# Attention pipeline deepened by one tick, and the per-pass step order rearranged across pass boundaries

A Trainium2 kernel in raw Bass, reviewed for correctness before it was run.

## The reference

~~~python
import numpy as np
import jax
import jax.numpy as jnp
def _softmax(x, axis=-1):
    return jax.nn.softmax(x, axis=axis)
def _gelu(x):
    return jax.nn.gelu(x, approximate=True)
def _silu(x):
    return jax.nn.silu(x)
def _sigmoid(x):
    return jax.nn.sigmoid(x)
def _layernorm(x, axis=-1, eps=1e-05):
    m = jnp.mean(x, axis=axis, keepdims=True)
    v = jnp.var(x, axis=axis, keepdims=True)
    return (x - m) / jnp.sqrt(v + eps)
def _scatter_add(tgt, idx, src, axis=0):
    return tgt.at[idx].add(src)
def _segment_sum(src, seg, n):
    return jax.ops.segment_sum(src, seg, n)
kernel_name = 'mk_adj_resnorm_d2_adj_r2_930bb2'
def setup_inputs(seed: int=0):
    np.random.seed(seed)
    _w = jnp.asarray
    def _rec_inputs():
        import jax
        import jax.numpy as jnp
        _gk = jax.random.key(seed)
        x = -0.0002422 + 1 * jax.random.normal(jax.random.fold_in(_gk, 1), (128, 128, 512), jnp.float32)
        _w = (1.0 + jnp.arange(128, dtype=jnp.float32)) ** (-0.5)
        _w = _w / _w.mean()
        _pij = jnp.clip(0.125 * _w[:, None] * _w[None, :], 0.0, 1.0)
        _a = jax.random.uniform(jax.random.fold_in(_gk, 2), (128, 128, 128)) < _pij
        adj = _a.astype(jnp.int32)
        return (x, adj)
    x, adj = _rec_inputs()
    def _L0_gnn_setup():
        import jax, jax.numpy as jnp
        import numpy as np
        IN_DIM = 512
        OUT_DIM = 512
        BATCH = 128
        NUM_OBJS = 100
        key = jax.random.key(seed)
        k1, k2, k3, k4, k5 = jax.random.split(key, 5)
        stdv = 1.0 / np.sqrt(OUT_DIM)
        feature = jax.random.normal(k1, (BATCH, NUM_OBJS, IN_DIM), dtype=jnp.float32)
        graph = jax.random.randint(k2, (BATCH, NUM_OBJS, NUM_OBJS), 0, 2, dtype=jnp.int32)
        weight = jax.random.uniform(k3, (IN_DIM, OUT_DIM), dtype=jnp.float32, minval=-stdv, maxval=stdv)
        wq = jax.random.uniform(k4, (IN_DIM, OUT_DIM), dtype=jnp.float32, minval=-stdv, maxval=stdv)
        wk = jax.random.uniform(k5, (IN_DIM, OUT_DIM), dtype=jnp.float32, minval=-stdv, maxval=stdv)
        return {'feature': feature, 'graph': graph, 'weight': weight, 'wq': wq, 'wk': wk}
    _L0_gnn_all = _L0_gnn_setup()
    _L0_gnn_in = {k: v for k, v in _L0_gnn_all.items() if k in ('weight', 'wq', 'wk')}
    del _L0_gnn_all
    def _L1_gnn_setup():
        import jax, jax.numpy as jnp
        import numpy as np
        import math
        D_MODEL = 512
        N_HEADS = 16
        D_HEAD = D_MODEL // N_HEADS
        B, S = (4, 1024)
        key = jax.random.key(seed)
        ks = jax.random.split(key, 10)
        x = jax.random.normal(ks[0], (B, S, D_MODEL), dtype=jnp.float32)
        mask = jax.random.randint(ks[1], (B, S, S), 0, 2, dtype=jnp.int32)
        eye = jnp.eye(S, dtype=jnp.int32)[None]
        mask = jnp.maximum(mask, eye)
        std = 1.0 / math.sqrt(D_MODEL)
        Wq = jax.random.normal(ks[2], (D_MODEL, D_MODEL), dtype=jnp.float32) * std
        Wk = jax.random.normal(ks[3], (D_MODEL, D_MODEL), dtype=jnp.float32) * std
        Wv = jax.random.normal(ks[4], (D_MODEL, D_MODEL), dtype=jnp.float32) * std
        Wo = jax.random.normal(ks[5], (D_MODEL, D_MODEL), dtype=jnp.float32) * std
        bq = jnp.zeros((D_MODEL,), dtype=jnp.float32)
        bk = jnp.zeros((D_MODEL,), dtype=jnp.float32)
        bv = jnp.zeros((D_MODEL,), dtype=jnp.float32)
        bo = jnp.zeros((D_MODEL,), dtype=jnp.float32)
        return {'x': x, 'mask': mask, 'Wq': Wq, 'bq': bq, 'Wk': Wk, 'bk': bk, 'Wv': Wv, 'bv': bv, 'Wo': Wo, 'bo': bo}
    _L1_gnn_all = _L1_gnn_setup()
    _L1_gnn_in = {k: v for k, v in _L1_gnn_all.items() if k in ('Wq', 'bq', 'Wk', 'bk', 'Wv', 'bv', 'Wo', 'bo')}
    del _L1_gnn_all
    return {'x': x, 'adj': adj, 'L0_gnn_weight': _L0_gnn_in['weight'], 'L0_gnn_wq': _L0_gnn_in['wq'], 'L0_gnn_wk': _L0_gnn_in['wk'], 'L1_gnn_Wq': _L1_gnn_in['Wq'], 'L1_gnn_bq': _L1_gnn_in['bq'], 'L1_gnn_Wk': _L1_gnn_in['Wk'], 'L1_gnn_bk': _L1_gnn_in['bk'], 'L1_gnn_Wv': _L1_gnn_in['Wv'], 'L1_gnn_bv': _L1_gnn_in['bv'], 'L1_gnn_Wo': _L1_gnn_in['Wo'], 'L1_gnn_bo': _L1_gnn_in['bo']}
def reference(x, adj, L0_gnn_weight, L0_gnn_wq, L0_gnn_wk, L1_gnn_Wq, L1_gnn_bq, L1_gnn_Wk, L1_gnn_bk, L1_gnn_Wv, L1_gnn_bv, L1_gnn_Wo, L1_gnn_bo):
    import jax
    import jax.numpy as jnp
    def _L0_gnn_ref(feature, graph, weight, wq, wk):
        import jax, jax.numpy as jnp
        import numpy as np
        IN_DIM = 512
        OUT_DIM = 512
        BATCH = 128
        NUM_OBJS = 100
        output = jnp.einsum('bni,io->bno', feature, weight)
        q = jnp.einsum('bni,io->bno', feature, wq)
        k = jnp.einsum('bni,io->bno', feature, wk)
        alpha = jnp.einsum('bno,bmo->bnm', q, k)
        alpha = jnp.maximum(alpha, 0.0) * (graph != 0).astype(alpha.dtype)
        alpha = jax.nn.softmax(alpha, axis=1)
        return jnp.einsum('bnm,bmo->bno', alpha, output)
    def _L1_gnn_ref(x, mask, Wq, bq, Wk, bk, Wv, bv, Wo, bo):
        import jax, jax.numpy as jnp
        import numpy as np
        import math
        D_MODEL = 512
        N_HEADS = 16
        D_HEAD = D_MODEL // N_HEADS
        B, S = (4, 1024)
        b, s, _ = x.shape
        scale = 1.0 / math.sqrt(D_HEAD)
        def heads(t):
            return t.reshape(b, s, N_HEADS, D_HEAD).transpose(0, 2, 1, 3)
        q = heads(x @ Wq + bq)
        k = heads(x @ Wk + bk)
        v = heads(x @ Wv + bv)
        scores = jnp.einsum('bhqd,bhkd->bhqk', q, k) * scale
        scores = jnp.where(mask[:, None] == 0, -jnp.inf, scores)
        attn = jax.nn.softmax(scores, axis=-1)
        out = jnp.einsum('bhqk,bhkd->bhqd', attn, v)
        out = out.transpose(0, 2, 1, 3).reshape(b, s, D_MODEL)
        return out @ Wo + bo
    x = _layernorm(x + _L0_gnn_ref(x, adj, L0_gnn_weight, L0_gnn_wq, L0_gnn_wk), axis=-1)
    x = _layernorm(x + _L1_gnn_ref(x, adj, L1_gnn_Wq, L1_gnn_bq, L1_gnn_Wk, L1_gnn_bk, L1_gnn_Wv, L1_gnn_bv, L1_gnn_Wo, L1_gnn_bo), axis=-1)
    return x
_drawn_inputs = setup_inputs
def setup_inputs(seed=0):
    import zlib
    import numpy as np
    out = dict(_drawn_inputs(seed))
    spreads = {'L1_gnn_bq': (0.0, 0.271),
     'L1_gnn_bk': (0.0, 0.8),
     'L1_gnn_bv': (0.0, 0.1),
     'L1_gnn_bo': (0.0, 0.1)}
    factors = {}
    for name, (base, spread) in spreads.items():
        noise = np.random.default_rng([zlib.crc32(name.encode()), seed]).standard_normal(out[name].shape)
        drawn = base * np.exp(spread * noise) if base else spread * noise
        out[name] = jnp.asarray(drawn.astype(out[name].dtype))
    for name, factor in factors.items():
        out[name] = (out[name] * factor).astype(out[name].dtype)
    return out
~~~

## The kernel before

This version passed the check below.

~~~python
from contextlib import ExitStack
import concourse.bass as bass
from concourse import mybir
F32 = mybir.dt.float32
F16 = mybir.dt.float16
I32 = mybir.dt.int32
ALU = mybir.AluOpType
ACT = mybir.ActivationFunctionType
AX_X = mybir.AxisListType.X
P = 128
EPS = 1e-5
HEADS = 16
DH = 32
GB = 4
KT = 4
D = KT * P
TOK = GB * P
QUADS = HEADS // 4
STEPS = GB * QUADS
X_SCALE = 8.0
W_SCALE = 32.0
PROJ = X_SCALE * W_SCALE
ALPHA_UNSCALE = 1.0 / (PROJ * X_SCALE)
P0_SCALE = 1024.0
P1_SCALE = 256.0
SCORE_UNSCALE = float(DH) ** -0.5 / (PROJ * PROJ)
MASKED = 1.0e30
SM_BUFS = 4
LATE = (2, 3)
LAST = GB - 1
def ticks(*of):
    out = []
    for s in of:
        if s < STEPS:
            out += [("S", s), ("exp", s)]
        if 0 <= s - 1 < STEPS:
            out.append(("pT", s - 1))
        if 0 <= s - 2 < STEPS:
            out.append(("PV", s - 2))
            if (s - 2) % QUADS == QUADS - 1:
                out.append(("o", (s - 2) // QUADS))
    return out
def pass_order():
    return (
        [("x_parts", n) for n in range(GB)] + [("xT", t) for t in range(3)] + [("adj01", 0), ("xT", 3), ("oT", LAST)]
        + [("adjT", 0), ("adjT", 1), *ticks(0), ("fin", LAST)]
        + [("t", 0), *ticks(1), ("norm1", LAST), ("residual1", LAST), ("t", 1), ("t", 2), *ticks(2), ("t", 3), *ticks(3)]
        + [("alpha", 0), ("alpha", 1), ("v", 2), ("p0", 0), *ticks(4), ("p0", 1), ("v", 3), ("mask_size", 0)]
        + [("z", t) for t in range(4)] + [*ticks(5), ("g", 0), ("oT", 0), ("g", 1), ("norm0", 0), *ticks(6), ("g", 2)]
        + [("norm0", 1), ("yT", 0), ("g", 3), ("norm0", 2), ("yT", 1), ("load_next", 0), *ticks(7), ("fin", 0), ("norm0", 3), ("yT", 2), *ticks(8)]
        + [("norm1", 0), ("yT", 3), *ticks(9), ("oT", 1), ("q", 0), ("fin", 1), ("k", 0), *ticks(10), ("norm1", 1), ("q", 1), *ticks(11), ("k", 1), ("q", 2), *ticks(12)]
        + [("k", 2), *ticks(13), ("oT", 2), ("q", 3), *ticks(14), ("k", 3), *ticks(15), ("stack", 0), ("mask", 0)]
        + [("fin", 2), *ticks(16), ("v", 0), ("norm1", 2), *ticks(17), ("v", 1)]
        + [("residual1", n) for n in range(LAST)]
    )
FRONT_STEPS = "x_parts xT adj01 adjT t alpha p0 mask_size z g norm0 yT q k stack mask load_next".split()
def age(what, k):
    if what == "v":
        return int(k in LATE)
    if what == "residual1":
        return int(k == LAST)
    if what in FRONT_STEPS:
        return 0
    return 1 + int(what in ("oT", "fin", "norm1") and k == LAST)
def order(lo, hi):
    return [step for step in pass_order() if lo <= age(*step) <= hi]
JOBS = [step for step in pass_order() if step[0] in ("xT", "adjT", "t", "alpha", "v", "z", "g", "yT", "q", "k")]
HI_JOBS = [step for step in JOBS if step[0] not in ("adjT", "alpha", "g")]
def count(group, per_group, k):
    reg, offset = group
    const = offset * per_group + k
    return const if reg is None else reg * per_group + const
def before(group, n):
    return (group[0], group[1] - n)
def is_at(group, n):
    return group[0] is None and group[1] == n
def graph_layers(nc, x, adj, w0, wq0, wk0, wq, bq, wk, bk, wv, bv, wo, bo, out):
    groups = x.shape[0] // GB
    x_d = x.rearrange("(g b) n d -> g b n d", b=GB)
    adj_d = adj.rearrange("(g b) n m -> g n b m", b=GB)
    out_d = out.rearrange("(g b) n d -> g b n d", b=GB)
    with ExitStack() as ctx:
        def sb(name, shape, dt=F32):
            return ctx.enter_context(nc.sbuf_tensor(name, shape, dt))
        def ps(name):
            return ctx.enter_context(nc.psum_tensor(name, [P, 512], F32))
        def sem(name):
            return ctx.enter_context(nc.semaphore(name))
        HI, LO = 0, 1
        W_A, W_0, W_Q, W_K, W_V, W_O = (sb(n, [P, 2, KT, D], F16) for n in ("W_A", "W_0", "W_Q", "W_K", "W_V", "W_O"))
        ident = sb("ident", [P, P])
        bqk = sb("bqk", [P, 2, KT])
        bvc = sb("bvc", [P, KT])
        bo_all = sb("bo_all", [P, D])
        mhalf = sb("mhalf", [P, 1])
        x_sb = sb("x_sb", [P, GB, D])
        adj_i = sb("adj_i", [P, GB, P], I32)
        adj01 = sb("adj01", [P, GB, P])
        adjT = sb("adjT", [P, GB, P])
        x_p = sb("x_p", [P, 2, GB, D], F16)
        xT = sb("xT", [P, 2, KT, TOK], F16)
        yT = sb("yT", [P, 2, KT, TOK], F16)
        bT = sb("bT", [P, 2, KT, TOK], F16)
        e0 = sb("e0", [P, GB, P])
        p0 = sb("p0", [P, 2, GB, P], F16)
        NMAX, NMAXU, SUM, INV, INVP = range(5)
        st0 = sb("st0", [P, 5, GB])
        y_sb = sb("y_sb", [P, GB, D])
        ln0 = sb("ln0", [P, GB, 10])
        qk = sb("qk", [P, 2, 2, KT, TOK], F16)
        keys = sb("keys", [P, 3, GB])
        maskb = sb("maskb", [P, GB, P])
        q_st = sb("q_st", [3 * DH, HEADS, TOK], F16)
        k_st = sb("k_st", [3 * DH, HEADS, TOK], F16)
        v_p = sb("v_p", [P, 2, GB, D], F16)
        yb = sb("yb", [P, GB, D])
        sm = sb("sm", [P, SM_BUFS, 4, P])
        nmax = sb("nmax", [P, SM_BUFS, 4])
        e1 = sb("e1", [P, 2, 4, P])
        esum = sb("esum", [P, 2, HEADS])
        einv = sb("einv", [P, HEADS])
        pT = sb("pT", [P, 2, 2, 4 * P], F16)
        o_sb = sb("o_sb", [P, D])
        oT = sb("oT", [P, 2, KT * P], F16)
        z_sb = sb("z_sb", [P, 2, D])
        ln1 = sb("ln1", [P, 2, 10])
        fbank = [ps(f"front{i}") for i in range(3)]
        s_bank, pt_bank, pv_bank, ot_bank, fin_bank = (ps(n) for n in ("s_bank", "pt_bank", "pv_bank", "ot_bank", "fin_bank"))
        w_loaded = [sem(f"w_loaded{n}") for n in range(6)]
        bias_loaded = sem("bias_loaded")
        ident_zero = sem("ident_zero")
        consts_ready = sem("consts_ready")
        turned = sem("turned")
        turned_q = sem("turned_q")
        turned_k = sem("turned_k")
        a_full = sem("a_full")
        w_hi = sem("w_hi")
        bv_ready = sem("bv_ready")
        bias_ready = sem("bias_ready")
        setup_done = sem("setup_done")
        x_loaded = sem("x_loaded")
        adj_loaded = sem("adj_loaded")
        f_full = sem("f_full")
        f_hi = sem("f_hi")
        f_free = sem("f_free")
        adj01_ready = sem("adj01_ready")
        xhi_ready = sem("xhi_ready")
        xlo_ready = sem("xlo_ready")
        a_max = sem("a_max")
        a_maxu = sem("a_maxu")
        a_exp = sem("a_exp")
        a_inv = sem("a_inv")
        a_invp = sem("a_invp")
        p0hi_ready = sem("p0hi_ready")
        p0_ready = sem("p0_ready")
        bn0 = sem("bn0")
        var0 = sem("var0")
        eps0 = sem("eps0")
        sum0 = sem("sum0")
        rstd0 = sem("rstd0")
        y_ready = sem("y_ready")
        keys_any = sem("keys_any")
        keys_inv = sem("keys_inv")
        keys_big = sem("keys_big")
        mask_ready = sem("mask_ready")
        stack_loaded = sem("stack_loaded")
        yb_ready = sem("yb_ready")
        s_full = sem("s_full")
        sm_ready = sem("sm_ready")
        nmax_ready = sem("nmax_ready")
        exp_done = sem("exp_done")
        pt_full = sem("pt_full")
        pthi_ready = sem("pthi_ready")
        pt_ready = sem("pt_ready")
        pv_done = sem("pv_done")
        einv_ready = sem("einv_ready")
        o_ready = sem("o_ready")
        ot_full = sem("ot_full")
        othi_ready = sem("othi_ready")
        ot_ready = sem("ot_ready")
        fin_full = sem("fin_full")
        z_ready = sem("z_ready")
        bn1 = sem("bn1")
        var1 = sem("var1")
        eps1 = sem("eps1")
        sum1 = sem("sum1")
        rstd1 = sem("rstd1")
        out_ready = sem("out_ready")
        out_stored = [sem(f"out_stored{n}") for n in range(2)]
        def wait(eng, s, value):
            if not (isinstance(value, int) and value <= 0):
                eng.wait_ge(s, value)
        def run_passes(eng, step):
            for p in (0, 1):
                for what, k in order(0, p):
                    step(what, k, (None, p - age(what, k)))
            with eng.Fori(2, groups) as i:
                for what, k in order(0, 2):
                    step(what, k, (i, -age(what, k)))
            for p in (0, 1):
                for what, k in order(1 + p, 2):
                    step(what, k, (None, groups + p - age(what, k)))
        def job_number(at, job, jobs=JOBS):
            n, late = jobs.index(job), jobs.index(("v", LATE[0]))
            if is_at(at, 0) and n < late:
                n += len(LATE)
            if is_at(at, groups):
                n -= late
            return count(at, len(jobs), n)
        def jobs_done(at, *job):
            return job_number(at, job) + 1
        def his_done(at, *job):
            return job_number(at, job, HI_JOBS) + 1
        def front_bank(at, *job):
            assert len(JOBS) % len(fbank) == 0
            place = (None, 0) if is_at(at, 0) else (None, groups) if is_at(at, groups) else (None, 1)
            return fbank[job_number(place, job) % len(fbank)]
        def v_pass(g, k):
            return before(g, -age("v", k))
        def raw(parts):
            return parts.bitcast(F32).rearrange("p (t o) -> p t o", t=KT)
        raw_q0 = y_sb[:, :, :]
        raw_k0 = yb[:, :, :]
        raw_w = [raw(t[:, :, :, :].rearrange("p a b c -> p (a b c)")) for t in (x_p, v_p, yT, bT)]
        raw_o = sm[:, :, :, :].rearrange("p a b c -> p a (b c)")
        raw_w.append(raw_o)
        q0T = raw(qk[:, 0, :, :, :].rearrange("p a b c -> p (a b c)"))
        k0T = raw(qk[:, 1, :, :, :].rearrange("p a b c -> p (a b c)"))
        split = [W_0, W_Q, W_K, W_V, W_O]
        setup_bank = fbank + [s_bank, pt_bank, pv_bank, ot_bank, fin_bank]
        bv_all = o_sb[:, :].rearrange("p (t n) -> p t n", t=KT)
        SETUP = 10
        block = ctx.enter_context(nc.Block())
        @block.sync
        def _(sp):
            for n, (dst, w) in enumerate([(raw_q0, wq0), (raw_k0, wk0)]):
                sp.dma_start(dst, w.rearrange("(t p) o -> p t o", p=P)).then_inc(w_loaded[0], 16)
            for n, w in enumerate([w0, wq, wk, wv, wo]):
                sp.dma_start(raw_w[n], w.rearrange("(t p) o -> p t o", p=P)).then_inc(w_loaded[n + 1], 16)
            for dst, b in [(bqk[:, 0, :], bq), (bqk[:, 1, :], bk), (bvc[:, :], bv)]:
                sp.dma_start(dst, b.rearrange("(t p) -> p t", p=P), allow_slow_non_contiguous=True).then_inc(bias_loaded, 16)
            sp.dma_start(bo_all[:, :], bo.rearrange("(a d) -> a d", a=1).to_broadcast([P, D])).then_inc(bias_loaded, 16)
            def load(g):
                if not is_at(g, 0):
                    sp.wait_ge(f_free, jobs_done(before(g, 1), "g", GB - 1))
                for b in range(GB):
                    src = x_d[g[1] if g[0] is None else g[0]]
                    sp.dma_start(x_sb[:, b, :], src[b, :, :]).then_inc(x_loaded, 16)
                wait(sp, adj01_ready, count(g, 1, 0))
                src = adj_d[g[1] if g[0] is None else g[0]]
                sp.dma_start(adj_i[:, :, :], src).then_inc(adj_loaded, 16)
            def stack(f):
                sp.wait_ge(f_free, jobs_done(f, "k", KT - 1))
                wait(sp, s_full, count(f, STEPS, 0))
                for dst, n, parts in ((q_st, 0, (HI, LO, HI)), (k_st, 1, (HI, HI, LO))):
                    for r in range(4):
                        for row, part in enumerate(parts):
                            sp.dma_start(dst[row * DH:(row + 1) * DH, r:HEADS:4, :],
                                         qk[r * DH:(r + 1) * DH, n, part, :, :]).then_inc(stack_loaded, 16)
            def store(b, g):
                sp.wait_ge(out_ready, count(g, GB, b + 1))
                dst = out_d[g[1]] if g[0] is None else out_d[g[0] + g[1]]
                sp.dma_start(dst[b, :, :], z_sb[:, b % 2, :]).then_inc(out_stored[b % 2], 16)
            steps = [w for w in pass_order() if w[0] in ("norm1", "stack", "load_next")]
            cut = steps.index(("load_next", 0))
            def run(these, at, ages=(0, 1, 2)):
                for what, k in these:
                    if age(what, k) in ages and what == "stack":
                        stack(at)
                    elif age(what, k) in ages:
                        store(k, before(at, age(what, k)))
            early, late = steps[:cut], steps[cut + 1:]
            load((None, 0))
            load((None, 1))
            run(late, (None, 0), (0,))
            run(early, (None, 1), (0, 1))
            with sp.Fori(2, groups) as i:
                load((i, 0))
                run(late, (i, -1), (0, 1))
                run(early, (i, 0))
            run(late, (None, groups - 1), (0, 1))
            run(early + late, (None, groups), (1, 2))
            run(early + late, (None, groups + 1), (2,))
            for n in range(2):
                sp.wait_ge(out_stored[n], 16 * groups * GB // 2)
        @block.tensor
        def _(pe):
            def split_product(bank, left, right, k, of, last_inc=None):
                for n, (a, b) in enumerate([(HI, HI), (HI, LO), (LO, HI)]):
                    mm = pe.matmul(bank, left(a), right(b), start=(k == 0 and n == 0), stop=(k == of - 1 and n == 2))
                return mm
            pe.wait_ge(consts_ready, 1)
            pe.wait_ge(w_loaded[0], 32)
            for n, w in enumerate((raw_q0, raw_k0)):
                for o in range(KT):
                    for t in range(KT):
                        mm = pe.transpose(setup_bank[4 * n + o][:, t * P:(t + 1) * P], w[:, t, o * P:(o + 1) * P], ident[:, :])
                    mm.then_inc(turned, 1)
            pe.wait_ge(turned_q, KT)
            pe.wait_ge(turned_k, KT)
            for t in range(KT):
                for o in range(KT):
                    mm = pe.matmul(setup_bank[t][:, :], q0T[:, o, t * P:(t + 1) * P], k0T[:, o, :], start=(o == 0), stop=(o == KT - 1))
                mm.then_inc(a_full, 1)
            pe.wait_ge(bv_ready, KT)
            pe.wait_ge(w_loaded[5], 16)
            for t in range(KT):
                mm = pe.matmul(setup_bank[KT][:, :], bv_all[:, t, :], raw_o[:, t, :], start=(t == 0), stop=(t == KT - 1))
            mm.then_inc(a_full, 1)
            pe.wait_ge(setup_done, SETUP)
            pe.sem_inc(f_full, len(LATE))
            def step(what, k, g):
                def bank_for(at):
                    wait(pe, f_free, jobs_done(at, what, k) - len(fbank))
                    return front_bank(at, what, k)
                if what == "xT":
                    if k == 0:
                        pe.wait_ge(x_loaded, count(g, 16 * GB, 16 * GB))
                    bank = bank_for(g)
                    for n in range(GB):
                        mm = pe.transpose(bank[:, n * P:(n + 1) * P], x_sb[:, n, k * P:(k + 1) * P], ident[:, :])
                    mm.then_inc(f_full, 1)
                elif what == "adjT":
                    if k == 0:
                        pe.wait_ge(adj01_ready, count(g, 1, 1))
                    bank = bank_for(g)
                    for n in range(2):
                        mm = pe.transpose(bank[:, n * P:(n + 1) * P], adj01[:, 2 * k + n, :], ident[:, :])
                    mm.then_inc(f_full, 1)
                elif what == "t":
                    if k == 0:
                        pe.wait_ge(f_free, jobs_done(g, "xT", KT - 1))
                    bank = bank_for(g)
                    for t in range(KT):
                        mm = split_product(bank[:, :], lambda p: W_A[:, p, t, k * P:(k + 1) * P], lambda p: xT[:, p, t, :], t, KT)
                    mm.then_inc(f_full, 1)
                elif what == "alpha":
                    if k == 0:
                        pe.wait_ge(f_free, jobs_done(g, "t", KT - 1))
                    bank = bank_for(g)
                    for n in range(2):
                        tok = slice((2 * k + n) * P, (2 * k + n + 1) * P)
                        for t in range(KT):
                            mm = split_product(bank[:, n * P:(n + 1) * P], lambda p: xT[:, p, t, tok], lambda p: bT[:, p, t, tok], t, KT)
                    mm.then_inc(f_full, 1)
                elif what == "z":
                    if k == 0:
                        pe.wait_ge(p0_ready, count(g, GB, GB))
                        pe.wait_ge(xlo_ready, count(g, GB, GB))
                    bank = bank_for(g)
                    for n in range(GB):
                        mm = split_product(bank[:, n * P:(n + 1) * P], lambda p: x_p[:, p, n, k * P:(k + 1) * P], lambda p: p0[:, p, n, :], 0, 1)
                    mm.then_inc(f_full, 1)
                elif what == "g":
                    if k == 0:
                        pe.wait_ge(f_free, jobs_done(g, "z", KT - 1))
                    bank = bank_for(g)
                    for t in range(KT):
                        mm = split_product(bank[:, :], lambda p: bT[:, p, t, k * P:(k + 1) * P], lambda p: W_0[:, p, t, :], t, KT)
                    mm.then_inc(f_full, 1)
                elif what == "yT":
                    pe.wait_ge(y_ready, count(g, GB, k + 1))
                    bank = bank_for(g)
                    for t in range(KT):
                        mm = pe.transpose(bank[:, t * P:(t + 1) * P], y_sb[:, k, t * P:(t + 1) * P], ident[:, :])
                    mm.then_inc(f_full, 1)
                elif what in ("q", "k"):
                    if what == "q" and k == 0:
                        pe.wait_ge(f_free, jobs_done(g, "yT", GB - 1))
                    bank = bank_for(g)
                    w = W_Q if what == "q" else W_K
                    for t in range(KT):
                        mm = split_product(bank[:, :], lambda p: w[:, p, t, k * P:(k + 1) * P], lambda p: yT[:, p, t, :], t, KT)
                    mm.then_inc(f_full, 1)
                elif what == "v":
                    bank = bank_for(v_pass(g, k))
                    for t in range(KT):
                        mm = split_product(bank[:, :], lambda p: yT[:, p, t, k * P:(k + 1) * P], lambda p: W_V[:, p, t, :], t, KT)
                    mm.then_inc(f_full, 1)
                elif what == "S":
                    n, quad = divmod(k, QUADS)
                    if k == 0:
                        pe.wait_ge(stack_loaded, count(g, 24 * 16, 24 * 16))
                    wait(pe, sm_ready, count(g, STEPS, k))
                    for h in range(4):
                        head = 4 * quad + h
                        mm = pe.matmul(s_bank[:, h * P:(h + 1) * P], q_st[:, head, n * P:(n + 1) * P],
                                       k_st[:, head, n * P:(n + 1) * P], start=True, stop=True)
                    mm.then_inc(s_full, 1)
                elif what == "pT":
                    pe.wait_ge(exp_done, count(g, 4 * STEPS, 4 * (k + 1)))
                    wait(pe, pt_ready, count(g, STEPS, k))
                    for h in range(4):
                        mm = pe.transpose(pt_bank[:, h * P:(h + 1) * P], e1[:, k % 2, h, :], ident[:, :])
                    mm.then_inc(pt_full, 1)
                elif what == "PV":
                    n, quad = divmod(k, QUADS)
                    if k == 0:
                        pe.wait_ge(f_free, jobs_done(g, "v", LATE[0] - 1))
                    if k == LATE[0] * QUADS:
                        pe.wait_ge(f_free, jobs_done(v_pass(g, LAST), "v", LAST))
                    if quad == 0:
                        wait(pe, o_ready, count(g, GB, n))
                    pe.wait_ge(pt_ready, count(g, STEPS, k + 1))
                    for h in range(4):
                        cols = slice((4 * quad + h) * DH, (4 * quad + h + 1) * DH)
                        mm = split_product(pv_bank[:, cols], lambda p: pT[:, k % 2, p, h * P:(h + 1) * P], lambda p: v_p[:, p, n, cols], 0, 1)
                    mm.then_inc(pv_done, 1)
                elif what == "oT":
                    pe.wait_ge(o_ready, count(g, GB, k + 1))
                    wait(pe, ot_ready, count(g, GB, k))
                    for t in range(KT):
                        mm = pe.transpose(ot_bank[:, t * P:(t + 1) * P], o_sb[:, t * P:(t + 1) * P], ident[:, :])
                    mm.then_inc(ot_full, 1)
                elif what == "fin":
                    pe.wait_ge(ot_ready, count(g, GB, k + 1))
                    wait(pe, z_ready, count(g, GB, k))
                    for t in range(KT):
                        mm = split_product(fin_bank[:, :], lambda p: oT[:, p, t * P:(t + 1) * P], lambda p: W_O[:, p, t, :], t, KT)
                    mm.then_inc(fin_full, 1)
            run_passes(pe, step)
        @block.scalar
        def _(act):
            for o in range(KT):
                act.wait_ge(turned, KT + o + 1)
                act.activation(k0T[:, o, :], setup_bank[KT + o][:, :], ACT.Copy).then_inc(turned_k, 1)
            for n, w in enumerate(split):
                act.wait_ge(w_loaded[n + 1], 16)
                act.activation(w[:, HI, :, :], raw_w[n], ACT.Copy, scale=W_SCALE).then_inc(w_hi, 1)
            for t in range(KT):
                act.wait_ge(a_full, t + 1)
                act.activation(W_A[:, HI, t, :], setup_bank[t][:, :], ACT.Copy, scale=W_SCALE).then_inc(w_hi, 1)
            act.wait_ge(setup_done, SETUP)
            act.wait_ge(bias_ready, 1)
            act.sem_inc(f_hi, len(LATE))
            def step(what, k, g):
                def front_hi(dst, scale=1.0, bias=None, at=g):
                    act.wait_ge(f_full, jobs_done(at, what, k))
                    src = front_bank(at, what, k)[:, :]
                    if len(dst.shape) == 3:
                        src = src.rearrange("p (t n) -> p t n", t=KT)
                    if bias is None:
                        i = act.activation(dst, src, ACT.Copy, scale=scale)
                    else:
                        i = act.activation(dst, src, ACT.Identity, bias=bias, scale=scale)
                    i.then_inc(f_hi, 1)
                if what == "x_parts":
                    if k == 0:
                        act.wait_ge(x_loaded, count(g, 16 * GB, 16 * GB))
                        if not is_at(g, 0):
                            act.wait_ge(f_full, jobs_done(before(g, 1), "z", KT - 1))
                    act.activation(x_p[:, HI, k, :], x_sb[:, k, :], ACT.Copy).then_inc(xhi_ready, 1)
                elif what == "xT":
                    front_hi(xT[:, HI, k, :], X_SCALE)
                elif what == "t":
                    front_hi(bT[:, HI, k, :])
                elif what == "alpha":
                    act.wait_ge(a_maxu, count(g, 2, k + 1))
                    for n in (2 * k, 2 * k + 1):
                        act.activation(e0[:, n, :], e0[:, n, :], ACT.Exp, bias=st0[:, NMAXU, n:n + 1],
                                       scale=ALPHA_UNSCALE, accum_out=st0[:, SUM, n:n + 1]).then_inc(a_exp, 1)
                elif what == "p0":
                    act.wait_ge(a_invp, count(g, 2, k + 1))
                    for n in (2 * k, 2 * k + 1):
                        act.activation(p0[:, HI, n, :], e0[:, n, :], ACT.Copy, scale=st0[:, INVP, n:n + 1]).then_inc(p0hi_ready, 1)
                elif what == "z":
                    front_hi(bT[:, HI, k, :], X_SCALE / P0_SCALE)
                elif what == "yT":
                    front_hi(yT[:, HI, :, k * P:(k + 1) * P], X_SCALE)
                elif what in ("q", "k"):
                    if what == "q" and k == 0:
                        wait(act, stack_loaded, count(g, 24 * 16, 0))
                    n = int(what == "k")
                    front_hi(qk[:, n, HI, k, :], bias=bqk[:, n, k:k + 1])
                elif what == "v":
                    front_hi(v_p[:, HI, k, :], at=v_pass(g, k))
                elif what == "exp":
                    n, quad = divmod(k, QUADS)
                    act.wait_ge(nmax_ready, count(g, STEPS, k + 1))
                    wait(act, pt_full, count(g, STEPS, max(k - 1, 0)))
                    if quad == 0:
                        wait(act, einv_ready, count(g, GB, max(n - 1, 0)))
                    for h in range(4):
                        head = 4 * quad + h
                        act.activation(e1[:, k % 2, h, :], sm[:, k % SM_BUFS, h, :], ACT.Exp,
                                       bias=nmax[:, k % SM_BUFS, h:h + 1],
                                       accum_out=esum[:, n % 2, head:head + 1]).then_inc(exp_done, 1)
                elif what == "pT":
                    act.wait_ge(pt_full, count(g, STEPS, k + 1))
                    wait(act, pv_done, count(g, STEPS, max(k - 1, 0)))
                    act.activation(pT[:, k % 2, HI, :], pt_bank[:, :], ACT.Copy, scale=P1_SCALE).then_inc(pthi_ready, 1)
                elif what == "oT":
                    act.wait_ge(ot_full, count(g, GB, k + 1))
                    act.activation(oT[:, HI, :], ot_bank[:, :], ACT.Copy).then_inc(othi_ready, 1)
            run_passes(act, step)
        @block.vector
        def _(dve):
            def lo_part(dst, src, scale, hi):
                return dve.scalar_tensor_tensor(out=dst, in0=src, scalar=scale, in1=hi, op0=ALU.mult, op1=ALU.subtract)
            def two(parts):
                return parts.rearrange("p a b -> p (a b)")
            for o in range(KT):
                dve.wait_ge(turned, o + 1)
                dve.tensor_copy(q0T[:, o, :], setup_bank[o][:, :]).then_inc(turned_q, 1)
            dve.wait_ge(bias_loaded, 64)
            dve.wait_ge(consts_ready, 1)
            dve.tensor_scalar(bqk[:, :, :], bqk[:, :, :], PROJ, None, ALU.mult).then_inc(bias_ready, 1)
            for t in range(KT):
                dve.tensor_scalar(bv_all[:, t, :], ident[:, :], 0.0, bvc[:, t:t + 1], ALU.mult, ALU.add).then_inc(bv_ready, 1)
            for n, w in enumerate(split):
                dve.wait_ge(w_hi, n + 1)
                lo_part(two(w[:, LO, :, :]), two(raw_w[n]), W_SCALE, two(w[:, HI, :, :])).then_inc(setup_done, 1)
            for t in range(KT):
                dve.wait_ge(w_hi, len(split) + t + 1)
                lo_part(W_A[:, LO, t, :], setup_bank[t][:, :], W_SCALE, W_A[:, HI, t, :]).then_inc(setup_done, 1)
            dve.wait_ge(a_full, KT + 1)
            dve.tensor_tensor(bo_all[:, :], setup_bank[KT][:, :], bo_all[:, :], ALU.add).then_inc(setup_done, 1)
            dve.wait_ge(setup_done, SETUP)
            dve.sem_inc(f_free, len(LATE))
            def step(what, k, g):
                def front_lo(dst, hi, scale=1.0, at=g):
                    dve.wait_ge(f_hi, his_done(at, what, k))
                    lo_part(dst, front_bank(at, what, k)[:, :], scale, hi).then_inc(f_free, 1)
                if what == "adj01":
                    dve.wait_ge(adj_loaded, count(g, 16, 16))
                    wait(dve, mask_ready, count(g, GB, 0))
                    dve.tensor_scalar(adj01[:, :, :], adj_i[:, :, :], 0, None, ALU.not_equal).then_inc(adj01_ready, 1)
                elif what == "xT":
                    front_lo(xT[:, LO, k, :], xT[:, HI, k, :], X_SCALE)
                elif what == "adjT":
                    dve.wait_ge(f_full, jobs_done(g, what, k))
                    dve.tensor_copy(adjT[:, 2 * k:2 * k + 2, :].rearrange("p a b -> p (a b)"),
                                    front_bank(g, what, k)[:, 0:2 * P]).then_inc(f_free, 1)
                elif what == "t":
                    front_lo(bT[:, LO, k, :], bT[:, HI, k, :])
                elif what == "alpha":
                    pair = slice(2 * k, 2 * k + 2)
                    dve.wait_ge(f_full, jobs_done(g, what, k))
                    dve.wait_ge(f_free, jobs_done(g, "adjT", 1))
                    dve.scalar_tensor_tensor(out=two(e0[:, pair, :]), in0=front_bank(g, what, k)[:, 0:2 * P], scalar=0.0,
                                             in1=two(adjT[:, pair, :]), op0=ALU.max, op1=ALU.mult).then_inc(f_free, 1)
                    dve.wait_ge(f_free, jobs_done(g, what, k))
                    dve.tensor_reduce(st0[:, NMAX, pair], e0[:, pair, :], AX_X, ALU.max, negate=True).then_inc(a_max, 1)
                    dve.wait_ge(a_max, count(g, 2, k + 1))
                    dve.tensor_scalar(st0[:, NMAXU, pair], st0[:, NMAX, pair], ALPHA_UNSCALE, None, ALU.mult).then_inc(a_maxu, 1)
                elif what == "p0":
                    pair = slice(2 * k, 2 * k + 2)
                    dve.wait_ge(a_exp, count(g, GB, 2 * k + 2))
                    dve.reciprocal(st0[:, INV, pair], st0[:, SUM, pair]).then_inc(a_inv, 1)
                    dve.wait_ge(a_inv, count(g, 2, k + 1))
                    dve.tensor_scalar(st0[:, INVP, pair], st0[:, INV, pair], P0_SCALE, None, ALU.mult).then_inc(a_invp, 1)
                    dve.wait_ge(a_invp, count(g, 2, k + 1))
                    for n in (2 * k, 2 * k + 1):
                        dve.wait_ge(p0hi_ready, count(g, GB, n + 1))
                        lo_part(p0[:, LO, n, :], e0[:, n, :], st0[:, INVP, n:n + 1], p0[:, HI, n, :]).then_inc(p0_ready, 1)
                elif what == "mask_size":
                    dve.wait_ge(adj01_ready, count(g, 1, 1))
                    dve.tensor_reduce(keys[:, 0, :], adj01[:, :, :], AX_X, ALU.max).then_inc(keys_any, 1)
                    dve.wait_ge(keys_any, count(g, 1, 1))
                    dve.reciprocal(keys[:, 1, :], keys[:, 0, :]).then_inc(keys_inv, 1)
                    dve.wait_ge(keys_inv, count(g, 1, 1))
                    dve.scalar_tensor_tensor(out=keys[:, 2, :], in0=keys[:, 0, :], scalar=MASKED, in1=keys[:, 1, :],
                                             op0=ALU.mult, op1=ALU.mult).then_inc(keys_big, 1)
                elif what == "mask":
                    dve.wait_ge(keys_big, count(g, 1, 1))
                    wait(dve, sm_ready, count(g, STEPS, 0))
                    for n in range(GB):
                        dve.tensor_scalar(maskb[:, n, :], adj01[:, n, :], 1.0, keys[:, 2, n:n + 1],
                                          ALU.subtract, ALU.mult).then_inc(mask_ready, 1)
                elif what == "z":
                    front_lo(bT[:, LO, k, :], bT[:, HI, k, :], X_SCALE / P0_SCALE)
                elif what == "g":
                    dve.wait_ge(f_full, jobs_done(g, what, k))
                    wait(dve, yb_ready, count(g, GB, k + 1 - GB))
                    dve.scalar_tensor_tensor(out=y_sb[:, k, :], in0=front_bank(g, what, k)[:, :], scalar=1.0 / PROJ,
                                             in1=x_sb[:, k, :], op0=ALU.mult, op1=ALU.add).then_inc(f_free, 1)
                    dve.wait_ge(f_free, jobs_done(g, what, k))
                    dve.bn_stats(ln0[:, k, 0:6], y_sb[:, k, :]).then_inc(bn0, 1)
                    dve.wait_ge(bn0, count(g, GB, k + 1))
                    dve.memset(ln0[:, k, 8:9], EPS).then_inc(eps0, 1)
                    dve.bn_aggr(ln0[:, k, 6:8], ln0[:, k, 0:6]).then_inc(var0, 1)
                elif what == "norm0":
                    dve.wait_ge(rstd0, count(g, GB, k + 1))
                    dve.tensor_scalar(y_sb[:, k, :], y_sb[:, k, :], ln0[:, k, 6:7], ln0[:, k, 9:10],
                                      ALU.subtract, ALU.mult).then_inc(y_ready, 1)
                elif what == "yT":
                    dve.wait_ge(f_hi, his_done(g, what, k))
                    tok = slice(k * P, (k + 1) * P)
                    lo_part(yT[:, LO, :, tok], front_bank(g, what, k)[:, :].rearrange("p (t n) -> p t n", t=KT), X_SCALE,
                            yT[:, HI, :, tok]).then_inc(f_free, 1)
                elif what in ("q", "k"):
                    n = int(what == "k")
                    dve.wait_ge(f_hi, his_done(g, what, k))
                    dve.scalar_tensor_tensor(out=qk[:, n, LO, k, :], in0=front_bank(g, what, k)[:, :],
                                             scalar=bqk[:, n, k:k + 1], in1=qk[:, n, HI, k, :],
                                             op0=ALU.add, op1=ALU.subtract).then_inc(f_free, 1)
                elif what == "v":
                    front_lo(v_p[:, LO, k, :], v_p[:, HI, k, :], at=v_pass(g, k))
                elif what == "S":
                    n, quad = divmod(k, QUADS)
                    if k == 0:
                        dve.wait_ge(mask_ready, count(g, GB, GB))
                    dve.wait_ge(s_full, count(g, STEPS, k + 1))
                    wait(dve, exp_done, count(g, 4 * STEPS, max(4 * (k + 1 - SM_BUFS), 0)))
                    dve.scalar_tensor_tensor(out=sm[:, k % SM_BUFS, :, :], in0=s_bank[:, :].rearrange("p (h m) -> p h m", h=4),
                                             scalar=SCORE_UNSCALE, in1=maskb[:, n, :].unsqueeze(1).to_broadcast([P, 4, P]),
                                             op0=ALU.mult, op1=ALU.add).then_inc(sm_ready, 1)
                    dve.wait_ge(sm_ready, count(g, STEPS, k + 1))
                    dve.tensor_reduce(nmax[:, k % SM_BUFS, :], sm[:, k % SM_BUFS, :, :], AX_X, ALU.max, negate=True).then_inc(nmax_ready, 1)
                elif what == "pT":
                    dve.wait_ge(pthi_ready, count(g, STEPS, k + 1))
                    lo_part(pT[:, k % 2, LO, :], pt_bank[:, :], P1_SCALE, pT[:, k % 2, HI, :]).then_inc(pt_ready, 1)
                elif what == "o":
                    dve.wait_ge(exp_done, count(g, 4 * STEPS, HEADS * (k + 1)))
                    dve.reciprocal(einv[:, :], esum[:, k % 2, :]).then_inc(einv_ready, 1)
                    dve.wait_ge(einv_ready, count(g, GB, k + 1))
                    dve.wait_ge(pv_done, count(g, STEPS, QUADS * (k + 1)))
                    wait(dve, ot_full, count(g, GB, k))
                    dve.scalar_tensor_tensor(out=o_sb[:, :].rearrange("p (h d) -> p h d", h=HEADS),
                                             in0=pv_bank[:, :].rearrange("p (h d) -> p h d", h=HEADS),
                                             scalar=X_SCALE / (P1_SCALE * PROJ),
                                             in1=einv[:, :].unsqueeze(2).to_broadcast([P, HEADS, DH]),
                                             op0=ALU.mult, op1=ALU.mult).then_inc(o_ready, 1)
                elif what == "oT":
                    dve.wait_ge(othi_ready, count(g, GB, k + 1))
                    lo_part(oT[:, LO, :], ot_bank[:, :], 1.0, oT[:, HI, :]).then_inc(ot_ready, 1)
                elif what == "fin":
                    dve.wait_ge(fin_full, count(g, GB, k + 1))
                    dve.wait_ge(yb_ready, count(g, GB, k + 1))
                    wait(dve, out_stored[k % 2], count(g, 32, 16 * (k // 2)))
                    dve.scalar_tensor_tensor(out=z_sb[:, k % 2, :], in0=fin_bank[:, :], scalar=1.0 / PROJ,
                                             in1=yb[:, k, :], op0=ALU.mult, op1=ALU.add).then_inc(z_ready, 1)
                    dve.wait_ge(z_ready, count(g, GB, k + 1))
                    dve.bn_stats(ln1[:, k % 2, 0:6], z_sb[:, k % 2, :]).then_inc(bn1, 1)
                    dve.wait_ge(bn1, count(g, GB, k + 1))
                    dve.memset(ln1[:, k % 2, 8:9], EPS).then_inc(eps1, 1)
                    dve.bn_aggr(ln1[:, k % 2, 6:8], ln1[:, k % 2, 0:6]).then_inc(var1, 1)
                elif what == "norm1":
                    dve.wait_ge(rstd1, count(g, GB, k + 1))
                    dve.tensor_scalar(z_sb[:, k % 2, :], z_sb[:, k % 2, :], ln1[:, k % 2, 6:7], ln1[:, k % 2, 9:10],
                                      ALU.subtract, ALU.mult).then_inc(out_ready, 1)
            run_passes(dve, step)
        @block.gpsimd
        def _(pool):
            pool.memset(ident[:, :], 0.0).then_inc(ident_zero, 1)
            pool.memset(mhalf[:, :], -0.5).then_inc(ident_zero, 1)
            pool.wait_ge(ident_zero, 2)
            pool.affine_select(out=ident[:, :], in_=ident[:, :], compare_op=ALU.not_equal, fill=1.0,
                               base=0, pattern=[[-1, P]], channel_multiplier=1).then_inc(consts_ready, 1)
            pool.wait_ge(setup_done, SETUP)
            def step(what, k, g):
                def inverse_std(ln, eps_set, var_ready, eps_added, done, value):
                    pool.wait_ge(eps_set, value)
                    pool.wait_ge(var_ready, value)
                    pool.tensor_tensor(ln[:, 8:9], ln[:, 7:8], ln[:, 8:9], ALU.add).then_inc(eps_added, 1)
                    pool.wait_ge(eps_added, value)
                    pool.tensor_tensor(ln[:, 9:10], ln[:, 8:9], mhalf[:, :], ALU.pow).then_inc(done, 1)
                if what == "x_parts":
                    pool.wait_ge(xhi_ready, count(g, GB, k + 1))
                    pool.tensor_tensor(x_p[:, LO, k, :], x_sb[:, k, :], x_p[:, HI, k, :], ALU.subtract).then_inc(xlo_ready, 1)
                elif what == "g":
                    inverse_std(ln0[:, k, :], eps0, var0, sum0, rstd0, count(g, GB, k + 1))
                elif what == "fin":
                    inverse_std(ln1[:, k % 2, :], eps1, var1, sum1, rstd1, count(g, GB, k + 1))
                elif what == "residual1":
                    pool.wait_ge(y_ready, count(g, GB, k + 1))
                    wait(pool, z_ready, count(g, GB, k + 1 - GB))
                    pool.tensor_tensor(yb[:, k, :], y_sb[:, k, :], bo_all[:, :], ALU.add).then_inc(yb_ready, 1)
            run_passes(pool, step)
_INS = ["x", "adj", "L0_gnn_weight", "L0_gnn_wq", "L0_gnn_wk", "L1_gnn_Wq", "L1_gnn_bq", "L1_gnn_Wk", "L1_gnn_bk",
        "L1_gnn_Wv", "L1_gnn_bv", "L1_gnn_Wo", "L1_gnn_bo"]
def build(nc, shapes):
    args = [nc.dram_tensor(f"in_{n}", shapes[n][0], shapes[n][1], kind="ExternalInput").ap() for n in _INS]
    args.append(nc.dram_tensor("out_x", shapes["x"][0], F32, kind="ExternalOutput").ap())
    graph_layers(nc, *args)
def kernel(**inputs):
    import numpy as _np
    import concourse.bacc as _bacc
    from concourse.bass_utils import run_bass_kernel_spmd as _run
    arrays = {n: _np.ascontiguousarray(inputs[n]) for n in _INS}
    nc = _bacc.Bacc("TRN2", target_bir_lowering=False, num_devices=1)
    build(nc, {n: (a.shape, mybir.dt.from_np(a.dtype)) for n, a in arrays.items()})
    r = _run(nc, [{f"in_{n}": a for n, a in arrays.items()}], core_ids=[0])
    return r.results[0]["out_x"]
~~~

## The change

The change gives each softmax step more slack. Within a tick the transpose now trails the scores by two steps and the value product by three, so the tensor engine does not wait on a fresh exponential. The last two ticks of a group spill into the start of the next pass, and `age` marks `pT` 15, `PV` 14 and 15, and `o` 3 as two passes old. The front-end jobs, among them `("v", 2)`, `("v", 3)` and `x_parts`, are spread between the ticks to keep all engines fed.

~~~diff
--- before.py
+++ after.py
@@ -27,42 +27,46 @@
 MASKED = 1.0e30
 SM_BUFS = 4
 LATE = (2, 3)
 LAST = GB - 1
-def ticks(*of):
+def tick(s):
     out = []
-    for s in of:
-        if s < STEPS:
-            out += [("S", s), ("exp", s)]
-        if 0 <= s - 1 < STEPS:
-            out.append(("pT", s - 1))
-        if 0 <= s - 2 < STEPS:
-            out.append(("PV", s - 2))
-            if (s - 2) % QUADS == QUADS - 1:
-                out.append(("o", (s - 2) // QUADS))
+    if s < STEPS:
+        out.append(("S", s))
+    if 0 <= s - 2 < STEPS:
+        out.append(("pT", s - 2))
+    if s < STEPS:
+        out.append(("exp", s))
+    if 0 <= s - 3 < STEPS:
+        out.append(("PV", s - 3))
+        if (s - 3) % QUADS == QUADS - 1:
+            out.append(("o", (s - 3) // QUADS))
     return out
 def pass_order():
-    return (
-        [("x_parts", n) for n in range(GB)] + [("xT", t) for t in range(3)] + [("adj01", 0), ("xT", 3), ("oT", LAST)]
-        + [("adjT", 0), ("adjT", 1), *ticks(0), ("fin", LAST)]
-        + [("t", 0), *ticks(1), ("norm1", LAST), ("residual1", LAST), ("t", 1), ("t", 2), *ticks(2), ("t", 3), *ticks(3)]
-        + [("alpha", 0), ("alpha", 1), ("v", 2), ("p0", 0), *ticks(4), ("p0", 1), ("v", 3), ("mask_size", 0)]
-        + [("z", t) for t in range(4)] + [*ticks(5), ("g", 0), ("oT", 0), ("g", 1), ("norm0", 0), *ticks(6), ("g", 2)]
-        + [("norm0", 1), ("yT", 0), ("g", 3), ("norm0", 2), ("yT", 1), ("load_next", 0), *ticks(7), ("fin", 0), ("norm0", 3), ("yT", 2), *ticks(8)]
-        + [("norm1", 0), ("yT", 3), *ticks(9), ("oT", 1), ("q", 0), ("fin", 1), ("k", 0), *ticks(10), ("norm1", 1), ("q", 1), *ticks(11), ("k", 1), ("q", 2), *ticks(12)]
-        + [("k", 2), *ticks(13), ("oT", 2), ("q", 3), *ticks(14), ("k", 3), *ticks(15), ("stack", 0), ("mask", 0)]
-        + [("fin", 2), *ticks(16), ("v", 0), ("norm1", 2), *ticks(17), ("v", 1)]
-        + [("residual1", n) for n in range(LAST)]
-    )
+    return [
+        ("xT", 0), ("xT", 1), ("xT", 2), *tick(STEPS + 1), ("v", 2), ("adj01", 0), ("xT", 3), *tick(STEPS + 2),
+        ("adjT", 0), ("adjT", 1), *tick(0),
+        ("t", 0), ("oT", 3), ("x_parts", 0), *tick(1), ("t", 1), ("x_parts", 1), ("t", 2), ("x_parts", 2), *tick(2),
+        ("t", 3), ("x_parts", 3), *tick(3),
+        ("alpha", 0), ("alpha", 1), ("p0", 0), ("p0", 1), ("fin", 3), *tick(4), ("v", 3), ("mask_size", 0),
+        ("z", 0), ("z", 1), ("z", 2), ("z", 3), ("norm1", 3), ("residual1", 3), *tick(5),
+        ("g", 0), ("g", 1), ("norm0", 0), *tick(6), ("yT", 0), ("g", 2), ("norm0", 1), ("oT", 0), ("yT", 1), ("g", 3),
+        ("norm0", 2), ("load_next", 0), *tick(7), ("yT", 2), ("fin", 0), ("norm0", 3), ("yT", 3), *tick(8),
+        ("q", 0), ("norm1", 0), ("k", 0), *tick(9), ("q", 1), ("k", 1), *tick(10), ("q", 2), ("oT", 1), ("k", 2), *tick(11),
+        ("fin", 1), ("q", 3), *tick(12), ("norm1", 1), ("k", 3), *tick(13),
+        ("v", 0), *tick(14), ("v", 1), ("oT", 2), *tick(15), ("stack", 0), ("mask", 0), ("fin", 2), *tick(STEPS), ("norm1", 2),
+        ("residual1", 0), ("residual1", 1), ("residual1", 2),
+    ]
 FRONT_STEPS = "x_parts xT adj01 adjT t alpha p0 mask_size z g norm0 yT q k stack mask load_next".split()
 def age(what, k):
     if what == "v":
         return int(k in LATE)
     if what == "residual1":
         return int(k == LAST)
     if what in FRONT_STEPS:
         return 0
-    return 1 + int(what in ("oT", "fin", "norm1") and k == LAST)
+    late = k == LAST if what in ("o", "oT", "fin", "norm1") else (what, k) in tick(STEPS + 1) + tick(STEPS + 2)
+    return 1 + int(late)
 def order(lo, hi):
     return [step for step in pass_order() if lo <= age(*step) <= hi]
 JOBS = [step for step in pass_order() if step[0] in ("xT", "adjT", "t", "alpha", "v", "z", "g", "yT", "q", "k")]
 HI_JOBS = [step for step in JOBS if step[0] not in ("adjT", "alpha", "g")]
~~~

## The check

The check is the build for the chip, then a run in the instruction-level simulator with its race detector on. The run must end, and the outputs must be finite and agree with the reference within bounds. The ways it can end:

A. it passes
B. a data race: two accesses to the same memory (SBUF, PSUM or DRAM) that nothing orders, a PSUM bank conflict among them
C. a semaphore race: a wait that different increments can meet, or an increment or clear that is not ordered with a wait and can change what the wait sees
D. deadlock or hang: instructions wait on each other for ever, whether the build finds the cycle, the simulator stops, or the run times out
E. NaN or inf turns up in an output or on the way
F. wrong values: finite, but they differ from the reference by more than the check allows
G. a read of memory that was never written or still holds another tile's data, or an access out of bounds
H. the build refuses the kernel: no space, an operand or instruction that the hardware rules do not allow, or a check of the builder such as low-precision accumulation
I. the chip stops the program with an error

## The review, before the run

**Least trusted place: front-bank job numbering in the first and last passes.** `job_number` is unchanged, but the list it indexes is new. `JOBS` is now xT0 0, xT1 1, xT2 2, v2 3, xT3 4, adjT 5–6, t 7–10, alpha 11–12, v3 13, z 14–17, and so on to v1 35. There are 36 jobs, so the assert on `len(JOBS) % len(fbank)` holds.

Pass 0 skips v2 and v3. To compensate, `pe.sem_inc(f_full, len(LATE))` and its twins on `f_hi` and `f_free` start the counters at 2. `if is_at(at, 0) and n < late: n += len(LATE)` then shifts the jobs ahead of v2. This is exact only when v2 and v3 are neighbours in `JOBS`, as they were before (12 and 13). Now nine jobs lie between them. Each needs a shift of 1 and gets 0.

**Pass 0 worked out:**
- xT0, xT1 and xT2 get numbers 2, 3 and 4, in banks 2, 0 and 1. `f_full` reads 5 after xT2.
- xT3 has index 4, which is not below `late` = 3, so its number is 4 and its bank is `fbank[1]`, the bank of xT2.
- PE's `bank_for` waits for `f_free >= 5 - 3 = 2`. The initial increment already meets this, so PE writes xT3 into bank 1 straight behind xT2.
- ACT's read of xT2 waits only for `f_full >= 5`, and DVE's read only for `f_hi >= 5`. Nothing orders either read before the xT3 transposes.
- ACT's wait for xT3 is also `f_full >= 5`, met by xT2's increment, so ACT may read before xT3 is written.
- DVE's `his_done` for xT3 is also 5, one too low, so `xT[:, HI, 3, :]` may be read before ACT writes it.

PE writes and ACT/DVE reads therefore share one PSUM bank and all its partitions with no ordering. The Trainium skill's PSUM page describes such same-bank, same-quadrant overlap as a collision that hardware does not arbitrate. The waits for adjT, t and alpha are also one short. Numbers are correct again from z0 on.

**Last pass.** `if is_at(at, groups): n -= late` makes v2 number 0 but v3 number 10, where it should be 1. With 32 groups, PE's v3 waits for `f_free >= 1152 + 11 - 3 = 1160`, while only 1153 can arrive. That is a certain hang, but 32 passes after the first conflict.

**Checked and safe:**
- Steady-state passes run all 36 jobs in list order, so numbers and banks agree.
- `e1`: `exp(k)` waits for `pt_full` of step k-2. `pT(s-2)` precedes `exp(s)` on PE and ACT, so there is no cycle.
- `sm`, four slots: S(k) waits for `exp_done` of k-4.
- `pT` slots: ACT waits for `pv_done` of k-2, and PE issues `PV(s-4)` a tick earlier.
- `esum` and `einv`: exp 0 waits for the previous group's `o` 3, which now precedes tick 0 in the same pass.
- `age` gives 2 to exactly pT15, PV14, PV15, o3, oT3, fin3 and norm1 3. `order(1 + p, 2)` drains them.
- `v_p`: v2 follows PV11 of the previous group and v3 follows PV15, both in PE order.
- `x_p`: the z wait still covers both halves, and the next pass's rewrite waits for z3.
- SP: early is norm1 3; late is norm1 0, norm1 1, stack and norm1 2. Store ages and order match DVE.
- `q_st`, `k_st` and `maskb` are rewritten only after S15 of the previous group.
- Shapes, dtypes and numerics are untouched. `f_full`, `f_hi` and `f_free` each have one incrementing engine, so a semaphore race is unlikely.

The first fault in time is the bank 1 conflict around xT2 and xT3 in pass 0. A hang is the alternative if the race is not reported until the run ends.

A 2%, B 83%, C 2%, D 8%, E 1%, F 1%, G 2%, H 1%, I 0%.

Forecast: B.

## The result

The version failed with a data race.

~~~text
PsumBankConflict: PSUM bank conflict (core 0): Activation READ(front1) and the earlier PE WRITE(front1) both use PSUM bank 1, partitions 0-31, and nothing orders them: the earlier instruction is PE instruction #68 and engine Activation is only synchronized with PE instructions through #64. Two engines may not access one 2048-byte PSUM bank within the same 32-partition quadrant at the same time, reads included and whether or not their bytes overlap (here partitions 0-127 on PE and 0-127 on Activation): the bank is one single-ported RAM per partition and the hardware does not arbitrate. On trn2 the NEFF runs to completion and NRT reports TRAINIUM_NC_ERROR_TYPE_PSUM_COLLISION (NRT_EXEC_COMPLETED_WITH_ERR, code 1004), a colliding read can return corrupted data and a colliding Activation or DVE write is mostly dropped; measured for every pairing of a PE write, an Activation read or write and a DVE read or write in one block, clean across quadrants and across banks. Order the two with a semaphore wait, or put them on different banks. (neuron-cc's scheduler fences such pairs, in a pass concourse does not run; Tile serializes the accesses to each PSUM bank.)
Prior Instruction I-331 :  PE Matmult out=[dt.float32@front1_set+384:[[512, 128], [1, 128]]] in=[dt.float32@ident_set:[[128, 128], [1, 128]], dt.float32@x_sb_set+1920:[[2048, 128], [1, 128]]] start_tensor_calc=True stop_tensor_calc=True is_transpose=True tile_size=(128, 128) tile_position=(0, 0)  update:S[f_full]++1
Current Instruction I-3190 : ACT Activation wait:S[f_full]>=5 out=[dt.float16@xT_set+1024:[[4096, 128], [1, 512]]] in=[dt.float32@front1_set:[[512, 128], [1, 512]], 0, 8, 0] func=ActivationFunctionType.Copy  update:S[f_hi]++1
~~~

## The repair

A later version passed the same check. Against the failing version:

~~~diff
--- before.py
+++ after.py
@@ -205,11 +205,12 @@
                 for what, k in order(1 + p, 2):
                     step(what, k, (None, groups + p - age(what, k)))
         def job_number(at, job, jobs=JOBS):
-            n, late = jobs.index(job), jobs.index(("v", LATE[0]))
-            if is_at(at, 0) and n < late:
-                n += len(LATE)
+            n = jobs.index(job)
+            late = [m for m, j in enumerate(jobs) if age(*j)]
+            if is_at(at, 0):
+                n += sum(m > n for m in late)
             if is_at(at, groups):
-                n -= late
+                n = late.index(n)
             return count(at, len(jobs), n)
         def jobs_done(at, *job):
             return job_number(at, job) + 1
~~~

## Why

**The lines.** The change leaves `job_number` alone but reorders the list it indexes. `("v", 2)` now stands between `("xT", 2)` and `("xT", 3)`, and `("v", 3)` stands after `alpha` and the tick that follows it. In `JOBS` they sit at indices 3 and 13. In the earlier version they sat at 12 and 13, side by side.

Pass 0 runs neither of them, because `age` gives both 1. The counters are started at 2 by `pe.sem_inc(f_full, len(LATE))` and its twins on `f_hi` and `f_free`. A job ahead of both late jobs therefore needs +2, a job between them +1, and a job after both 0. The old rule gives +2 ahead of v2 and 0 everywhere else:

`if is_at(at, 0) and n < late:`
`n += len(LATE)`

That was exact while no job stood between the two. Now nine do: xT3, two adjT, four t and two alpha. Each is numbered one too low.

**How the message comes about.**
- xT0, xT1 and xT2 get numbers 2, 3 and 4, hence banks 2, 0 and 1. `f_full` climbs from 2 to 5.
- xT3 has index 4 and gets no shift, so its number is also 4 and its bank is `fbank[1]` again.
- PE's `bank_for` for xT3 waits for `f_free` ≥ 5 − 3 = 2, which the initial increment alone satisfies.
- ACT's read of xT2 waits for `f_full` ≥ 5, which xT2's last transpose satisfies.

The report matches this. The prior instruction reads `x_sb_set+1920`, which is 3·512 + 3·128, so it is xT3's transpose of n = 3. The current one writes `xT_set+1024`, which is `xT[:, HI, 2, :]`, and waits for `S[f_full]>=5`.

The instruction numbers agree as well. Setup issues 32 transposes, 16 matmuls and 4 more matmuls, 52 in all. xT0 to xT2 then end at #64, and xT3 ends at #68.

**The repair.** It finds the late jobs from the list itself: `late = [m for m, j in enumerate(jobs) if age(*j)]`. `n += sum(m > n for m in late)` then adds one for each late job still ahead. xT3 becomes number 5 in `fbank[2]`. PE waits for `f_free` ≥ 3, which is xT0's release of that bank, and ACT waits for `f_full` ≥ 6. This restores the order between writer and reader, so it is a cure. The same function with `HI_JOBS` corrects the `f_hi` waits, where the late indices are 3 and 9.

The line `n = late.index(n)` has nothing to do with this message. It concerns pass `groups`, the last pass with front-bank jobs, where v2 and v3 are the only such jobs left. The old `n -= late` made v3 number 10 instead of 1. PE would have waited for `f_free` ≥ 1160 when 1153 is the most that arrives with 32 groups. That hang is arithmetic from the code and was not run.

The repair touches nothing else, and the repaired version passes. The new tick order, the new ages and the rest of the rearranged pass therefore pass the check as they stand.

**Not settled.** The run stopped at its first report. Whether the other short waits in pass 0 (adjT, t, alpha, and ACT's and DVE's sides of xT3) would each have been reported is not run. Neither is the pass 0 fix without the last-pass line.

## On a chip

Yes, it would do harm: the Trainium skill's PSUM page says a PE write and a ScalarE read on one bank and quadrant at the same time raise `PSUM_COLLISION`, that hardware does not arbitrate, and that the colliding read mostly gets wrong data. By the code, even without exact overlap in time, xT3 may replace xT2 in bank 1 before ACT or DVE has read it, so those parts of `xT` would be wrong. The unsatisfiable `f_free` wait in pass `groups` would hang a chip too; that rests on the code's arithmetic and is not run.

## The review in hindsight

The review found the fault and its letter. The deciding step was to ask what the unchanged `job_number` assumes about the changed list: "This is exact only when v2 and v3 are neighbours in `JOBS`". It then put numbers to pass 0 and arrived at bank 1, xT2 against xT3, and the wait `f_full >= 5`, all three of which stand in the tool's message.

It also derived the last-pass hang separately (1160 against 1153) and placed it after the bank conflict, which is why it chose B over D. The buffers it listed as safe were left untouched by the repair, and the repaired version passed. No real flaw shows.

## What to carry to other kernels

When a change reorders a schedule list, re-read every unchanged function that turns a position in that list into a semaphore value or a bank number, and look for assumptions of adjacency. Compute the numbers for the first and last passes separately, because in a kernel like this one the skipped jobs are corrected for there; the steady state can be exact while both ends are wrong. Check that two successive jobs never get the same number, since that gives them the same bank and lets the earlier job's semaphore value release the later job's reader. Deriving the correction from the list, as the repair does, removes the assumption of adjacency; the remaining ones, here that no front-bank job is more than one pass late and that the counters start at the number of late jobs, still have to be checked at the next reordering.
